# A change to a kernel

A Trainium2 kernel in raw Bass. Each change is traced through the code before it is run; then its result is given, and at the end why.

## The inputs

From the reference program:

~~~python
kernel_name = 'mk_adaln_ffn_d1_seqx_r4_8bed85'
~~~

The reference program's inputs, by name, type and shape:

~~~text
x: float32 [64, 64, 1024]
cond_128: float32 [64, 128]
fside_S_0: float32 [64]
L0_cond_weight: float32 [64, 16, 9]
L0_cond_c_weight: float32 [64, 128]
L0_ffn_gate: float32 [8, 16]
L0_ffn_kernel: float32 [1024, 1024]
L0_ffn_bias: float32 [1024]
L0_ffn_lora_A: float32 [16, 32, 1024]
L0_ffn_lora_B: float32 [16, 1024, 32]
L0_ffn_lora_A_shared: float32 [32, 1024]
L0_ffn_lora_B_shared: float32 [1024, 32]
~~~

## The kernel

This version passes the check below. Parts that the changes do not touch are left out, as marked.

~~~python
import numpy as np
import concourse.bass as bass
from concourse import mybir
from contextlib import ExitStack
F32 = mybir.dt.float32
F32R = mybir.dt.float32r
ALU = mybir.AluOpType
ACT = mybir.ActivationFunctionType
AX = mybir.AxisListType
P = 128
NS, C, L = 64, 64, 1024
D = 1024
G, CG, TAPS = 4, 16, 9
CD = 128
NL, R = 16, 32
NB = 8
SB = NS // NB
J = 8
CH, CL = 4, 4
MB = L // J + 1
HALO = TAPS // 2
KC = 8
R8, RQ = 8, R // 8
STACK = 3 * R
ROWS = STACK + 2
PAD = J - 1
WIN = 2 * J
XM = [0, 17, 33, 49, 66, 82, 98, 114, MB]
XC = len(XM) - 1
XH = 4
XSPLIT = XM[XH]
XLOAD = XSPLIT * J - HALO
# ... lines 33 to 45 stand in the diff
    ctx = ExitStack()
    with ctx:
        def sb(name, shape, dt=F32):
            return ctx.enter_context(nc.sbuf_tensor(name, shape, dt))
        def ps(name, shape):
            return ctx.enter_context(nc.psum_tensor(name, shape, F32))
        def sem(name):
            return ctx.enter_context(nc.semaphore(name))
        def early(*specs):
            with ExitStack() as own:
                return [own.enter_context(nc.sbuf_tensor(*s)) for s in specs]
        w_hi = sb("w_hi", [P, KC, D], F32R)
        w_raw, = early(("w_raw", [P, KC, D], F32))
        w_lo = sb("w_lo", [P, KC, D], F32R)
        y_hi0, y_lo0 = sb("y_hi0", [P, 2, KC, P], F32R), sb("y_lo0", [P, 2, KC, P], F32R)
        z_all, = early(("z_all", [C, WIN, CG, J], F32))
        as_st, bs_st, as_rep, bs_rep = early(("as_st", [P, KC, P], F32R), ("bs_st", [P, D], F32R),
                                             ("as_rep", [P, L], F32), ("bs_rep", [P, R, R], F32))
# ... lines 64 to 81 stand in the diff
            ("w_pad", [C, CG, PAD + TAPS + PAD], F32), ("cond_nat", [NS, CD], F32), ("cw_nat", [C, CD], F32),
            ("cond_t", [CD, NS], F32), ("cw_rep", [P, G, J, CG], F32), ("cbias", [1, C], F32),
            ("bias_rep", [1, G, J, CG], F32), ("ones", [1, NS], F32), ("gate_nat", [NB, NL], F32),
            ("gate_rep", [NB, NL, R8], F32), ("diag", [P, R8], F32))
# ... lines 86 to 93 stand in the diff
        spare = ps("spare", [P, 512])
        rank = ps("rank", [P, 512])
        ident_ready, halo_zero, pad_zero = sem("ident_ready"), sem("halo_zero"), sem("pad_zero")
        cw_in, cond_in, cbias_in, gate_in = sem("cw_in"), sem("cond_in"), sem("cbias_in"), sem("gate_in")
        as_in, bs_in, bias_in, bias_put = sem("as_in"), sem("bs_in"), sem("bias_in"), sem("bias_put")
        x_first = [sem(f"x_first{i}") for i in range(2)]
        kern_in = [sem(f"kern_in{ma}") for ma in range(4)]
        la_in, lb_in = [sem(f"la_in{q}") for q in range(RQ)], sem("lb_in")
        z_done, t_tr, thi_done, tlo_done = sem("z_done"), sem("t_tr"), sem("thi_done"), sem("tlo_done")
        cond_tr, cond_cp, cwrep_done, biasrep_done = sem("cond_tr"), sem("cond_cp"), sem("cwrep_done"), sem("biasrep_done")
        ctx_mm, ctx_done = sem("ctx_mm"), sem("ctx_done")
        gate_cp, gate_tr, diag_done, gmix_done = sem("gate_cp"), sem("gate_tr"), sem("diag_done"), sem("gmix_done")
        bs_turned, bs_hi, bs_lo = sem("bs_turned"), sem("bs_hi"), sem("bs_lo")
        as_hi, as_lo = sem("as_hi"), sem("as_lo")
        bias_split, ones_put = sem("bias_split"), sem("ones_put")
        w_mm, w_sum, whi_done, wlo_done = sem("w_mm"), sem("w_sum"), sem("whi_done"), sem("wlo_done")
# ... lines 110 to 116 stand in the diff
        ax_ready, ax_half, ax_summed = sem("ax_ready"), sem("ax_half"), sem("ax_summed")
        axhi_done, axlo_done = sem("axhi_done"), sem("axlo_done")
        tile_done, main_free = sem("tile_done"), sem("main_free")
        res_in = [sem(f"res_in{g}") for g in range(G)]
        stored = [sem(f"stored{g}") for g in range(G)]
# ... lines 122 to 142 stand in the diff
            at, end = ((0, XLOAD), (XLOAD, L))[half]
            for ch in chs:
                eng.dma_start(x_in[ch * 32:(ch + 1) * 32, :, HALO + at:HALO + end],
                              x_v[ch, 0:32, :, at:end]).then_inc(x_first[half], 16)
# ... lines 147 to 153 stand in the diff
        @block.sync
        def _(sp):
            sp.dma_start(cbias[:, :], cond_bias.rearrange("(a c) -> a c", a=1)).then_inc(cbias_in, 16)
# ... lines 157 to 183 left out
            def store(b, g):
                sp.wait_ge(main_free, b * G + (g + 1))
                put(b, g)
            def put(b, g):
                sp.dma_start(out_t[g, bass.ds(b * SB, SB)], res[:, g, :]).then_inc(stored[g], 16)
            sp.wait_ge(bs_hi, 1)
            sp.wait_ge(bs_lo, 1)
            load_res(0, 0)
# ... lines 192 to 198 stand in the diff
            for oh in range(2):
                for q, part in enumerate((be_hi, be_lo, be_hi)):
                    sp.dma_start(b_cur[q * R:(q + 1) * R, oh * 512:(oh + 1) * 512].bitcast(F32),
                                 part[oh * 64:oh * 64 + R, 0, :].bitcast(F32)).then_inc(b_first, 16)
            sp.wait_ge(be_hid, RQ)
            sp.wait_ge(be_lod, RQ)
            for i, part in enumerate((be_hi, be_lo)):
# ... lines 206 to 245 left out
            for h in range(2):
                sp.wait_ge(main_free, NB * G + h)
                half = slice(h * 512, (h + 1) * 512)
# ... lines 249 to 252 left out
        def _(pool):
            nc.gpsimd.memset(ident[:, :], 0.0).then_inc(ident_ready, 1)
            pool.wait_ge(ident_ready, 1)
            nc.gpsimd.affine_select(out=ident[:, :], in_=ident[:, :], compare_op=ALU.not_equal, fill=1.0,
                                    base=0, pattern=[[-1, P]], channel_multiplier=1).then_inc(ident_ready, 1)
            nc.gpsimd.memset(ones[:, :], 1.0).then_inc(biasrep_done, 1)
            pool.wait_ge(cbias_in, 16)
            nc.gpsimd.tensor_copy(bias_rep[:, :, :, :], cbias[:, :].rearrange("a (g c) -> a g c", g=G)
# ... lines 261 to 286 stand in the diff
                                        ALU.subtract).then_inc(wlo_done, 1)
# ... lines 288 to 294 stand in the diff
                                    ALU.subtract).then_inc(bias_split, 1)
            pool.wait_ge(bias_split, 2)
            w_low(0)
            w_low(1)
# ... lines 299 to 307 stand in the diff
                pool.wait_ge(be_hid, b4 + 1)
                nc.gpsimd.tensor_tensor(be_lo[:, b4, :], be_raw[:, b4, :], be_hi[:, b4, :].bitcast(F32),
                                        ALU.subtract).then_inc(be_lod, 1)
# ... lines 311 to 324 stand in the diff
            x_low(2, 0, 1)
            unit(0, 1)
            with pool.Fori(1, NB - 1) as b:
                unit(b, 0)
                unit(b, 1)
            unit(NB - 1, 0, low=False)
        @block.scalar
        def _(act):
# ... lines 333 to 339 left out
            nc.scalar.activation(cond_t[:, :], rank[:, 0:NS], ACT.Copy).then_inc(cond_cp, 1)
            for w in range(2):
                act.wait_ge(t_tr, w + 1)
# ... lines 343 to 371 stand in the diff
            def a_high(b):
                nc.scalar.activation(a_part(0), a_row(b), ACT.Copy).then_inc(ahi_done, 1)
            def ax_high(u):
                act.wait_ge(ax_ready, u + 1)
                nc.scalar.activation(ax_sum[:, :], rank[R:2 * R, 0:2 * P], ACT.Copy).then_inc(ax_half, 1)
# ... lines 377 to 399 stand in the diff
                nc.scalar.activation(be_hi[:, b4, :], be_raw[:, b4, :], ACT.Copy).then_inc(be_hid, 1)
# ... lines 401 to 410 stand in the diff
                    ax_high(u)
# ... lines 412 to 425 stand in the diff
            unit(0, 1, rank_first=False)
            with act.Fori(1, NB - 1) as b:
                unit(b, 0)
                unit(b, 1)
            unit(NB - 1, 0, low=False)
            unit(NB - 1, 1, y=False, low=False)
        @block.vector
        def _(dve):
            nc.vector.memset(w_pad[:, :, 0:PAD], 0.0).then_inc(pad_zero, 1)
# ... lines 435 to 440 stand in the diff
            dve.wait_ge(cw_in, 16)
            wide = PAD + TAPS + PAD
            nc.vector.tensor_copy(z_all[:, :, :, :], bass.AP(w_pad[:, :, :].tensor, 0, [[CG * wide, C], [1, WIN], [wide, CG], [1, J]])
                                  ).then_inc(z_done, 1)
            dve.wait_ge(cond_cp, 1)
            nc.vector.tensor_copy(cw_rep[:, :, :, :], rank[:, NS:NS + C].rearrange("p (g c) -> p g c", g=G)
# ... lines 447 to 452 stand in the diff
                                        part.bitcast(F32), ALU.subtract).then_inc(tlo_done, 1)
            def x_turn(b, c):
                m0, m1 = XM[c], XM[c + 1]
                blocks = x_in[:, :, :].rearrange("p c (m j) -> p m c j", j=J)[:, m0:m1]
                nc.vector.transpose(x_tr[:, m0:m1, :, :].rearrange("p m n g -> p m (n g)"), blocks).then_inc(xt_done, 1)
            def x_turns(b, c0, c1):
# ... lines 459 to 466 stand in the diff
                u = b * 2 + h
                t, mh = order[i]
                dve.wait_ge(conv_ready, u * CT + (i + 1))
                if not (first and i < 2):
                    dve.wait_ge(y_turned, u * CT + (i - 1))
                term = ctx_all[:, 2 * h + t, bass.ds(b * SB, SB)].unsqueeze(1).broadcast_to([P, 64, SB])
                nc.vector.tensor_tensor(y_add[:, i % 2, :].rearrange("p (m n) -> p m n", n=SB),
                                        conv[i % 2][:, :].rearrange("p (m n) -> p m n", n=SB),
                                        term, ALU.add).then_inc(conv_free, 1)
                if first and i >= 2:
                    dve.wait_ge(y0_lo, i - 1)
                elif not first and isinstance(u, int) and u == 1 and i < 2:
                    dve.wait_ge(y0_lo, i + 3)
                elif not first:
                    dve.wait_ge(ylo_done, u * CT + (i - 1 - CT))
# ... lines 482 to 487 stand in the diff
                nc.vector.tensor_tensor(y_part(y_lo, 0, t, mh), y_stage[:, i % 2, :],
# ... lines 489 to 495 stand in the diff
                dve.wait_ge(kern_in[k // 2], 64)
                dve.wait_ge(w_mm, m + 1)
                nc.vector.tensor_tensor(w_raw[:, k, half], w_bank(m), w_raw[:, k, half], ALU.add).then_inc(w_sum, 1)
            def a_turn(q):
                dve.wait_ge(a_mm, q + 1)
                nc.vector.transpose(a_eff[:, :, :, q * R8:(q + 1) * R8].rearrange("p (h b) k r -> p h k b r", h=2),
                                    a_out(q)).then_inc(a_done, 1)
            def b_turn(s):
                dve.wait_ge(b_mm, s + 1)
# ... lines 505 to 511 stand in the diff
            t_low(0)
            t_low(1)
            x_first_low(0)
            dve.wait_ge(ctx_mm, 1)
            nc.vector.tensor_copy(ctx_all[:, :, :], rank[:, 256:512].rearrange("p (g n) -> p g n", g=G)).then_inc(ctx_done, 1)
            dve.wait_ge(bs_in, 48)
            nc.vector.transpose(bs_t[0:STACK, :].rearrange("r (p o) -> r o p", p=R), bs_rep[0:STACK, :, :]).then_inc(bs_turned, 1)
            dve.wait_ge(diag_done, 1)
            dve.wait_ge(gate_tr, 1)
            nc.vector.tensor_tensor(gmix[:, :, :], diag[:, :].unsqueeze(1).broadcast_to([P, NB, R8]),
                                    spare[:, 0:NB].unsqueeze(2).broadcast_to([P, NB, R8]), ALU.mult).then_inc(gmix_done, 1)
# ... lines 523 to 528 stand in the diff
            y_first_low(1)
            dve.wait_ge(x_first[1], 64)
# ... lines 531 to 543 left out
            y_tile(0, 0, 2, FIRST, first=True)
            y_first_low(2)
            w_add(6)
            w_add(7)
            y_tile(0, 0, 3, FIRST, first=True)
# ... lines 549 to 554 stand in the diff
            w_add(11)
            b_turn(2)
            b_turn(3)
            nc.vector.memset(x_in[:, :, 0:HALO], 0.0).then_inc(halo_zero, 1)
            nc.vector.memset(x_in[:, :, HALO + L:], 0.0).then_inc(halo_zero, 1)
            for m in range(12, 16):
                w_add(m)
            nc.vector.memset(ax_st[STACK:ROWS, :].bitcast(F32), 1.0).then_inc(ones_put, 1)
            y_tile(0, 1, 0)
            y_tile(0, 1, 1)
            def ax_steps(u):
                dve.wait_ge(ax_half, u + 1)
                nc.vector.tensor_tensor(ax_sum[:, :], rank[0:R, 0:2 * P], ax_sum[:, :], ALU.add).then_inc(ax_summed, 1)
                dve.wait_ge(axhi_done, u * 2 + 2)
                nc.vector.tensor_tensor(ax_st[2 * R:STACK, :], ax_sum[:, :],
                                        ax_st[0:R, :].bitcast(F32), ALU.subtract).then_inc(axlo_done, 1)
            def finish(b, g):
# ... lines 572 to 593 stand in the diff
            y_tile(0, 1, 3)
# ... lines 595 to 606 stand in the diff
                dve.wait_ge(tile_done, NB * G + h)
                nc.vector.tensor_tensor(res[:, G - 1, half], main[1][:, half], res[:, G - 1, half],
                                        ALU.add).then_inc(main_free, 1)
        @block.tensor
        def _(pe):
            mm = nc.tensor.matmul
# ... lines 613 to 617 left out
            for w in range(2):
                for s in range(J):
                    last = nc.tensor.transpose(main[0][:, (w * J + s) * C:(w * J + s + 1) * C],
# ... lines 621 to 626 left out
            for g in range(G):
                cols = rank[:, 256 + g * NS:256 + (g + 1) * NS]
                mm(cols, cw_rep[:, g, :, :].rearrange("p j c -> p (j c)"), cond_t[:, :], start=True, stop=False)
                last = mm(cols, bias_rep[:, g, :, :].rearrange("a j c -> a (j c)"), ones[:, :], start=False, stop=True)
            last.then_inc(ctx_mm, 1)
            def convolve(b, h, i, order=ORDER, first=False):
                u = b * 2 + h
                t, mh = order[i]
# ... lines 635 to 641 stand in the diff
                for lhs, rhs in ((t_hi, x_hi), (t_hi, x_lo), (t_lo, x_hi)):
                    if first and rhs is x_lo:
                        pe.wait_ge((x0_lo, x0_pool)[t], mh + 1)
# ... lines 645 to 659 stand in the diff
                else:
                    pe.wait_ge(w_sum, m - 1)
                mm(w_bank(m), as_st[0:STACK, m // 2, :], bs_st[0:STACK, (m % 2) * 512:(m % 2 + 1) * 512],
                   start=True, stop=True).then_inc(w_mm, 1)
            def mix_a(q):
                pe.wait_ge(la_in[q], 16)
                if q < 2:
                    pe.wait_ge(gmix_done, 1)
# ... lines 668 to 678 stand in the diff
                    pe.wait_ge(conv_free, CT)
                    pe.wait_ge(lb_in, 16)
                else:
                    pe.wait_ge(b_turned, s - 1)
                for oh in range(2):
                    last = mm(conv[s % 2][oh * 64:(oh + 1) * 64, :], gmix[:, :, :].rearrange("p b r -> p (b r)"),
                              lb[:, oh, s * 512:(s + 1) * 512], start=True, stop=True)
                last.then_inc(b_mm, 1)
# ... lines 687 to 692 left out
            def lowrank(t, halves=(0, 1)):
                for n in halves:
                    last = mm(main[t][:, n * 512:(n + 1) * 512], ax_st[0:ROWS, t * P:(t + 1) * P],
                              b_half(n), start=False, stop=True)
                last.then_inc(tile_done, 1)
            def with_a(h):
                for k in range(KC):
                    lhs = a_cur[:, k, :, :].rearrange("p a r -> p (a r)")
                    for y in (y_hi, y_lo):
                        last = mm(rank[0:2 * R, 0:2 * P], lhs, y[h][:, :, k, :],
# ... lines 703 to 720 left out
            def chunk(k, tiles=(0, 1)):
                if 0 in tiles:
                    pe.wait_ge(y0_lo, 2 if k < 4 else 4)
# ... lines 724 to 729 stand in the diff
            convolve(0, 0, 2, FIRST, first=True)
            merge(6)
            merge(7)
            chunk(1)
            convolve(0, 0, 3, FIRST, first=True)
# ... lines 735 to 767 left out
            def unit(b, h, y=True, final=False, late=False):
                u = b * 2 + h
                nb, nh = (b, 1) if h == 0 else (b + 1, 0)
                pe.wait_ge(ylo_done, u * CT - 2)
                pe.wait_ge(main_free, u * 2 - 1)
                for k in range(4):
                    dense(h, 0, k)
                pe.wait_ge(ylo_done, u * CT)
                pe.wait_ge(acur_done, b + 1)
# ... lines 777 to 793 stand in the diff
                        for k in range(KC):
                            dense(h, 1, k, (n,))
                        lowrank(1, (n,))
                    return
# ... lines 798 to 809 stand in the diff
            with pe.Fori(1, NB - 1) as b:
                unit(b, 0)
                unit(b, 1)
            unit(NB - 1, 0)
            unit(NB - 1, 1, y=False, final=True)
# ... lines 815 to 829 left out
~~~

## The check

Each version is built for the chip and then run in the instruction-level simulator with its race detector on. The run must end, and the outputs must be finite and agree with the reference within bounds. A version can fail by a data race, a semaphore race, a deadlock, NaN or inf, wrong values, a read of memory that it has not written, or a refusal by the build. The simulator fills memory that was never written with NaN and refuses most reads of bytes that still belong to an earlier tile.

## Change 1, to the kernel above

~~~diff
--- before.py
+++ after.py
@@ -33,13 +33,16 @@
 FIRST = ((0, 0), (1, 0), (0, 1), (1, 1))
 ORDER = ((0, 0), (0, 1), (1, 0), (1, 1))
 CT = 4
+NP = MB // 2
+FT = 6
+SUM, EVEN, ODD = range(3)
 def adaln_ffn(nc, x, cond, cond_bias, conv_w, cond_w, gate, kern, bias,
               lora_a, lora_b, lora_as, lora_bs, out):
     b_scratch = nc.dram_tensor("b_scratch", [2, NB, R, D], F32, kind="Internal").ap()
     x_v = x.rearrange("n (g ch cl) l -> ch (n g) cl l", g=G, ch=CH)
     x_t = x.rearrange("n (g co) l -> g n co l", g=G)
     out_t = out.rearrange("n (g co) l -> g n co l", g=G)
-    kern_v = kern.rearrange("(ma mm jh jl) d -> ma jh mm (jl d)", ma=4, mm=32, jh=4)
+    kern_v = kern.rearrange("(i m e h l) d -> i e h m (l d)", i=2, m=32, e=2, h=4)
     la_v = lora_a.rearrange("n (r q) l -> (n r) q l", q=RQ)
     lb_v = lora_b.rearrange("n (o8 ol) r -> (n o8) (ol r)", o8=R8)
     bias_v = bias.rearrange("(o8 oh ol) -> oh o8 ol", o8=R8, oh=2)
@@ -64,18 +67,20 @@
         y_hi1, y_lo1 = sb("y_hi1", [P, 2, KC, P], F32R), sb("y_lo1", [P, 2, KC, P], F32R)
         bs_t, bias_nat, bias_hi, bias_lo = early(("bs_t", [P, D], F32), ("bias_nat", [16, 64], F32),
                                                  ("bias_hi", [16, 64], F32R), ("bias_lo", [16, 64], F32R))
+        _, t01_raw = early(("res_front3", [P, 2, D], F32), ("t01_raw", [P, G, J, CG], F32))
         _, be_raw = early(("res_front", [P, 2, D], F32), ("be_raw", [P, RQ, 512], F32))
         _, be_lo = early(("res_front2", [P, 2, D], F32), ("be_lo", [P, RQ, 512], F32R))
         res = sb("res", [P, G, D])
         la, = early(("la", [P, RQ, L], F32))
-        be_hi = sb("be_hi", [P, RQ, 512], F32R)
+        be_hi, = early(("be_hi", [P, RQ, 512], F32R))
+        xd_hi, xd_lo = sb("xd_hi", [P, 2, NP, SB], F32R), sb("xd_lo", [P, 2, NP, SB], F32R)
         ax_st, ax_sum = sb("ax_st", [P, 2 * P], F32R), sb("ax_sum", [R, 2 * P])
         a_cur = sb("a_cur", [P, KC, 2, R], F32R)
-        sb("front_rest", [P, D])
+        t01_hi, t01_lo = sb("t01_hi", [P, G, J, CG], F32R), sb("t01_lo", [P, G, J, CG], F32R)
         lb, = early(("lb", [P, 2, 2048], F32))
         x_in = sb("x_in", [P, CL, L + 2 * HALO])
-        x_tr = sb("x_tr", [P, MB, SB, G])
-        x_hi, x_lo = sb("x_hi", [P, 2, MB, SB], F32R), sb("x_lo", [P, 2, MB, SB], F32R)
+        x_tr = sb("x_tr", [P, MB + 1, SB, G])
+        x_hi, x_lo = sb("x_hi", [P, 2, 2, NP + 1, SB], F32R), sb("x_lo", [P, 2, 2, NP + 1, SB], F32R)
         t_hi, t_lo = sb("t_hi", [P, G, WIN, CG], F32R), sb("t_lo", [P, G, WIN, CG], F32R)
         y_add, y_stage = sb("y_add", [P, 2, 512]), sb("y_stage", [P, 2, 512])
         (w_pad, cond_nat, cw_nat, cond_t, cw_rep, cbias, bias_rep, ones, gate_nat, gate_rep, diag) = early(
@@ -86,8 +91,8 @@
         a_eff = sb("a_eff", [P, NB, KC, R])
         b_cur = sb("b_cur", [P, D], F32R)
         ctx_all = sb("ctx_all", [P, G, NS])
-        ident = sb("ident", [P, P])
-        gmix = sb("gmix", [P, NB, R8])
+        ident, gmix = early(("ident", [P, P], F32), ("gmix", [P, NB, R8], F32))
+        xd = sb("xd", [P, NP, SB])
         y_hi, y_lo = (y_hi0, y_hi1), (y_lo0, y_lo1)
         main = [ps(f"main{i}", [P, D]) for i in range(2)]
         conv = [ps(f"conv{i}", [P, 512]) for i in range(2)]
@@ -110,7 +115,8 @@
         a_mm, a_done, b_mm, b_turned = sem("a_mm"), sem("a_done"), sem("b_mm"), sem("b_turned")
         be_hid, be_lod, be_out, b_first = sem("be_hid"), sem("be_lod"), sem("be_out"), sem("b_first")
         x0_hi, x0_lo, x0_pool, y0_lo = sem("x0_hi"), sem("x0_lo"), sem("x0_pool"), sem("y0_lo")
-        x_loaded, xt_done, xhi_done, xlo_done = sem("x_loaded"), sem("xt_done"), sem("xhi_done"), sem("xlo_done")
+        t01_copied, t01_sum, t01_split = sem("t01_copied"), sem("t01_sum"), sem("t01_split")
+        x_loaded, xt_done, xd_done, xhi_done, xlo_done = sem("x_loaded"), sem("xt_done"), sem("xd_done"), sem("xhi_done"), sem("xlo_done")
         conv_ready, conv_free = sem("conv_ready"), sem("conv_free")
         y_turned, yhi_done, ylo_done = sem("y_turned"), sem("yhi_done"), sem("ylo_done")
         ahi_done, acur_done, b_loaded = sem("ahi_done"), sem("acur_done"), sem("b_loaded")
@@ -122,21 +128,33 @@
         block = ctx.enter_context(nc.Block())
         def y_part(y, h, t, mh):
             return y[h][:, t, 4 * mh:4 * mh + 4, :].rearrange("p k s -> p (k s)")
+        def y_parity(y, h, t, e):
+            return y[h][:, t].rearrange("p (i e l) s -> p e i (l s)", i=2, e=2)[:, e]
+        def y_staged(e):
+            return y_stage[:, e, :].rearrange("p (i f) -> p i f", i=2)
+        def x_raw(g, i0=0, i1=NP + 1):
+            return x_tr[:, 2 * i0:2 * i1, :, g].rearrange("p (i e) n -> p e i n", e=2)
+        def x_block(e, i0, g):
+            return x_tr[:, 2 * i0 + e:2 * i0 + e + 2 * NP - 1:2, :, g]
+        def x_half(half):
+            return ((0, XSPLIT // 2), (XSPLIT // 2, NP + 1))[half]
         def x_part(t, half):
-            m0, m1 = ((0, XSPLIT), (XSPLIT, MB))[half]
-            return t[:, m0:m1, :]
+            i0, i1 = x_half(half)
+            return t[:, :, i0:i1, :]
         def a_row(b):
             return a_eff[:, bass.ds(b, 1), :, :].rearrange("p a k (q r) -> p (a k) q r", q=RQ)
         def a_part(i):
             return a_cur[:, :, i, :].rearrange("p k (r q) -> p k q r", q=RQ)
         def b_half(n):
             return b_cur[0:ROWS, :].rearrange("p (oh o8 ol) -> p o8 oh ol", oh=2, o8=R8)[:, 4 * n:4 * n + 4]
-        def ordered(t, jl):
-            return t.rearrange("p (q l) (h m) -> p q l h m", l=2, h=4)[:, :, jl]
-        def natural(t, jl):
-            return t.rearrange("p (q m h l) -> p q h m l", m=32, h=4, l=2)[:, :, :, :, jl]
+        def ordered(t, i, jl):
+            return t.rearrange("p (i e l) (h m) -> p i e l h m", i=2, e=2, h=4)[:, i, :, jl]
+        def natural(t, i, jl):
+            return t.rearrange("p (i m e h l) -> p i e h m l", i=2, m=32, e=2, h=4)[:, i, :, :, :, jl]
         def w_bank(m):
             return (spare, rank)[m % 2][:, :]
+        def f_bank(part):
+            return (conv[0], conv[1], spare)[part][:, :]
         def a_out(q):
             return main[1][:, (q % 2) * 512:(q % 2 + 1) * 512].rearrange("p (b k m) -> p b k m", b=2, m=32)
         def load_first(eng, half, chs):
@@ -147,7 +165,7 @@
         def load_w(eng, ma):
             for jh in range(4):
                 eng.dma_start(w_raw[jh * 32:(jh + 1) * 32, 2 * ma:2 * ma + 2, :].rearrange("m j d -> m (j d)"),
-                              kern_v[ma, jh]).then_inc(kern_in[ma], 16)
+                              kern_v[ma // 2, ma % 2, jh]).then_inc(kern_in[ma], 16)
         def load_shared(eng, q):
             eng.dma_start(as_rep[q * R:(q + 1) * R, :], lora_as).then_inc(as_in, 16)
             eng.dma_start(bs_rep[q * R:(q + 1) * R, :, :], lora_bs.rearrange("(p o) r -> p o r", p=R)).then_inc(bs_in, 16)
@@ -192,7 +210,7 @@
             sp.wait_ge(bias_put, 32)
             load_res(0, 1)
             sp.wait_ge(b_mm, RQ)
-            sp.wait_ge(halo_zero, 4)
+            sp.wait_ge(halo_zero, 5)
             load_x(1)
             sp.wait_ge(be_hid, 1)
             sp.wait_ge(be_lod, 1)
@@ -261,26 +279,38 @@
                                   .unsqueeze(2).broadcast_to([1, G, J, CG])).then_inc(biasrep_done, 1)
             def x_first_low(half):
                 pool.wait_ge(x0_hi, 2 * half + 2)
-                nc.gpsimd.tensor_tensor(x_part(x_lo[:, 1], half), x_part(x_tr[:, :, :, 1], half),
+                nc.gpsimd.tensor_tensor(x_part(x_lo[:, 1], half), x_raw(1, *x_half(half)),
                                         x_part(x_hi[:, 1], half).bitcast(F32), ALU.subtract).then_inc(x0_pool, 1)
             x_first_low(0)
             pool.wait_ge(x0_pool, 1)
-            for jl in range(2):
-                pool.wait_ge(as_hi, jl + 1)
-                nc.gpsimd.tensor_tensor(ordered(as_st[2 * R:STACK], jl), natural(as_rep[2 * R:STACK, :], jl),
-                                        ordered(as_st[2 * R:STACK], jl).bitcast(F32), ALU.subtract).then_inc(as_lo, 1)
+            for n in range(4):
+                i, jl = n // 2, n % 2
+                pool.wait_ge(as_hi, n + 1)
+                nc.gpsimd.tensor_tensor(ordered(as_st[2 * R:STACK], i, jl), natural(as_rep[2 * R:STACK, :], i, jl),
+                                        ordered(as_st[2 * R:STACK], i, jl).bitcast(F32), ALU.subtract).then_inc(as_lo, 1)
             pool.wait_ge(bs_hi, 1)
             nc.gpsimd.tensor_tensor(bs_st[R:2 * R, :], bs_t[R:2 * R, :], bs_st[R:2 * R, :].bitcast(F32),
                                     ALU.subtract).then_inc(bs_lo, 1)
-            def x_low(u, h, t, count=1):
-                pool.wait_ge(xhi_done, u * 2 + (t + 1))
-                nc.gpsimd.tensor_tensor(x_lo[:, t], x_tr[:, :, :, 2 * h + t], x_hi[:, t].bitcast(F32),
-                                        ALU.subtract).then_inc(xlo_done, count)
-            def y_low(u, h, i, order=ORDER):
-                t, mh = order[i]
+            def x_low_second(t):
+                pool.wait_ge(xhi_done, t + 1)
+                nc.gpsimd.tensor_tensor(x_lo[:, t], x_raw(2 + t), x_hi[:, t].bitcast(F32),
+                                        ALU.subtract).then_inc(xlo_done, 1)
+            def x_low(u, h, t):
+                pool.wait_ge(xhi_done, u * 4 + (2 * t - 5))
+                nc.gpsimd.tensor_tensor(xd_lo[:, t], xd[:, :, :], xd_hi[:, t].bitcast(F32), ALU.subtract).then_inc(xlo_done, 1)
+                pool.wait_ge(xhi_done, u * 4 + (2 * t - 4))
+                nc.gpsimd.tensor_tensor(x_lo[:, t, :, 0:NP], x_raw(2 * h + t, 0, NP), x_hi[:, t, :, 0:NP].bitcast(F32),
+                                        ALU.subtract).then_inc(xlo_done, 1)
+            def y_low_second(i):
+                t, mh = ORDER[i]
+                pool.wait_ge(yhi_done, CT + i + 1)
+                nc.gpsimd.tensor_tensor(y_part(y_lo, 1, t, mh), y_stage[:, i % 2, :],
+                                        y_part(y_hi, 1, t, mh).bitcast(F32), ALU.subtract).then_inc(ylo_done, 1)
+            def y_low(u, h, i):
+                t, e = i // 2, i % 2
                 pool.wait_ge(yhi_done, u * CT + (i + 1))
-                nc.gpsimd.tensor_tensor(y_part(y_lo, h, t, mh), y_stage[:, i % 2, :],
-                                        y_part(y_hi, h, t, mh).bitcast(F32), ALU.subtract).then_inc(ylo_done, 1)
+                nc.gpsimd.tensor_tensor(y_parity(y_lo, h, t, e), y_staged(e),
+                                        y_parity(y_hi, h, t, e).bitcast(F32), ALU.subtract).then_inc(ylo_done, 1)
             def w_low(k):
                 pool.wait_ge(whi_done, k + 1)
                 nc.gpsimd.tensor_tensor(w_lo[:, k, :], w_raw[:, k, :], w_hi[:, k, :].bitcast(F32),
@@ -288,7 +318,7 @@
             def a_low(b):
                 pool.wait_ge(ahi_done, b + 1)
                 nc.gpsimd.tensor_tensor(a_part(1), a_row(b), a_part(0).bitcast(F32), ALU.subtract).then_inc(acur_done, 1)
-            pool.wait_ge(as_lo, 2)
+            pool.wait_ge(as_lo, 4)
             pool.wait_ge(bs_lo, 1)
             pool.wait_ge(bias_split, 1)
             nc.gpsimd.tensor_tensor(bias_lo[:, :], bias_nat[:, :], bias_hi[:, :].bitcast(F32),
@@ -299,9 +329,9 @@
             x_first_low(1)
             w_low(2)
             w_low(3)
-            x_low(1, 1, 0, count=3)
+            x_low_second(0)
             w_low(4)
-            x_low(1, 1, 1)
+            x_low_second(1)
             a_low(0)
             w_low(5)
             for b4 in range(RQ):
@@ -311,14 +341,15 @@
             w_low(6)
             w_low(7)
             for i in range(CT):
-                y_low(1, 1, i)
+                y_low_second(i)
             def unit(b, h, y=True, low=True):
                 u = b * 2 + h
                 if y:
-                    for i in range(CT):
-                        y_low(u + 1, 1 - h, i)
-                        if low and i >= 2:
-                            x_low(u + 2, h, i - 2)
+                    for t in range(2):
+                        y_low(u + 1, 1 - h, 2 * t)
+                        y_low(u + 1, 1 - h, 2 * t + 1)
+                        if low:
+                            x_low(u + 2, h, t)
                 if low and h == 1:
                     a_low(b + 1)
             x_low(2, 0, 0)
@@ -343,29 +374,44 @@
                 nc.scalar.activation(t_hi[:, :, w * J:(w + 1) * J, :].rearrange("p g s c -> p s g c"),
                                      main[0][:, w * 512:(w + 1) * 512].rearrange("p (s g c) -> p s g c", s=J, g=G),
                                      ACT.Copy).then_inc(thi_done, 1)
+            nc.scalar.activation(t01_raw[:, :, :, :].rearrange("p g s c -> p s g c"),
+                                 main[0][:, 512:1024].rearrange("p (s g c) -> p s g c", s=J, g=G), ACT.Copy).then_inc(t01_copied, 1)
             act.wait_ge(gate_in, 16)
             nc.scalar.activation(gate_rep[:, :, :], gate_nat[:, :].unsqueeze(2).broadcast_to([NB, NL, R8]),
                                  ACT.Copy).then_inc(gate_cp, 1)
             def x_first_high(half):
                 act.wait_ge(xt_done, (half + 1) * XH)
                 for t in range(2):
-                    nc.scalar.activation(x_part(x_hi[:, t], half), x_part(x_tr[:, :, :, t], half), ACT.Copy).then_inc(x0_hi, 1)
+                    nc.scalar.activation(x_part(x_hi[:, t], half), x_raw(t, *x_half(half)), ACT.Copy).then_inc(x0_hi, 1)
             x_first_high(0)
             act.wait_ge(as_in, 48)
-            for jl in range(2):
-                nc.scalar.activation(ordered(as_st[0:STACK], jl), natural(as_rep[0:STACK, :], jl),
+            for n in range(4):
+                i, jl = n // 2, n % 2
+                nc.scalar.activation(ordered(as_st[0:STACK], i, jl), natural(as_rep[0:STACK, :], i, jl),
                                      ACT.Copy).then_inc(as_hi, 1)
             act.wait_ge(bs_turned, 1)
             nc.scalar.activation(bs_st[0:STACK, :], bs_t[0:STACK, :], ACT.Copy).then_inc(bs_hi, 1)
             act.wait_ge(bias_in, 32)
             nc.scalar.activation(bias_hi[:, :], bias_nat[:, :], ACT.Copy).then_inc(bias_split, 1)
-            def y_high(u, h, i, order=ORDER):
+            def y_high_first(u, i, order):
                 t, mh = order[i]
+                act.wait_ge(y_turned, u * CT + i + 1)
+                nc.scalar.activation(y_part(y_hi, u, t, mh), y_stage[:, i % 2, :], ACT.Copy).then_inc(yhi_done, 1)
+            def y_high(u, h, i):
+                t, e = i // 2, i % 2
                 act.wait_ge(y_turned, u * CT + (i + 1))
-                nc.scalar.activation(y_part(y_hi, h, t, mh), y_stage[:, i % 2, :], ACT.Copy).then_inc(yhi_done, 1)
+                nc.scalar.activation(y_parity(y_hi, h, t, e), y_staged(e), ACT.Copy).then_inc(yhi_done, 1)
             def x_high(u, h, t):
-                act.wait_ge(conv_ready, u * CT + (2 * t + 2 - CT))
-                nc.scalar.activation(x_hi[:, t], x_tr[:, :, :, 2 * h + t], ACT.Copy).then_inc(xhi_done, 1)
+                if isinstance(u, int) and u == 2:
+                    act.wait_ge(conv_ready, 2 * CT)
+                    act.wait_ge(b_first, 96)
+                    act.wait_ge(be_out, 128)
+                else:
+                    act.wait_ge(conv_ready, u * FT + (3 * t - 7))
+                act.wait_ge(xd_done, u * 4 + (2 * t - 7))
+                nc.scalar.activation(xd_hi[:, t], xd[:, :, :], ACT.Copy).then_inc(xhi_done, 1)
+                act.wait_ge(xd_done, u * 4 + (2 * t - 6))
+                nc.scalar.activation(x_hi[:, t, :, 0:NP], x_raw(2 * h + t, 0, NP), ACT.Copy).then_inc(xhi_done, 1)
             def w_high(k):
                 act.wait_ge(w_sum, 2 * k + 2)
                 nc.scalar.activation(w_hi[:, k, :], w_raw[:, k, :], ACT.Copy).then_inc(whi_done, 1)
@@ -377,23 +423,26 @@
                 act.wait_ge(ax_summed, u + 1)
                 for q in range(2):
                     nc.scalar.activation(ax_st[q * R:(q + 1) * R, :], ax_sum[:, :], ACT.Copy).then_inc(axhi_done, 1)
-            def x_high_first(t, count):
+            def x_high_second(t):
                 act.wait_ge(conv_ready, t + 3)
-                nc.scalar.activation(x_hi[:, t], x_tr[:, :, :, 2 + t], ACT.Copy).then_inc(xhi_done, count)
-            y_high(0, 0, 0, FIRST)
-            y_high(0, 0, 1, FIRST)
+                nc.scalar.activation(x_hi[:, t], x_raw(2 + t), ACT.Copy).then_inc(xhi_done, 1)
+            y_high_first(0, 0, FIRST)
+            y_high_first(0, 1, FIRST)
             w_high(0)
             w_high(1)
             x_first_high(1)
             w_high(2)
             act.wait_ge(a_done, RQ)
             a_high(0)
-            y_high(0, 0, 2, FIRST)
+            act.wait_ge(a_mm, RQ)
+            act.wait_ge(t01_sum, 1)
+            nc.scalar.activation(t01_hi[:, :, :, :], t01_raw[:, :, :, :], ACT.Copy).then_inc(t01_split, 1)
+            y_high_first(0, 2, FIRST)
             w_high(3)
-            x_high_first(0, 3)
-            y_high(0, 0, 3, FIRST)
+            x_high_second(0)
+            y_high_first(0, 3, FIRST)
             w_high(4)
-            x_high_first(1, 1)
+            x_high_second(1)
             w_high(5)
             act.wait_ge(b_turned, RQ)
             for b4 in range(RQ):
@@ -401,10 +450,10 @@
             w_high(6)
             w_high(7)
             act.wait_ge(w_mm, 2 * KC)
-            y_high(1, 1, 0)
-            y_high(1, 1, 1)
+            y_high_first(1, 0, ORDER)
+            y_high_first(1, 1, ORDER)
             ax_high(0)
-            y_high(1, 1, 2)
+            y_high_first(1, 2, ORDER)
             def unit(b, h, y=True, low=True, rank_first=True):
                 u = b * 2 + h
                 if rank_first:
@@ -412,14 +461,12 @@
                 if low and h == 1:
                     a_high(b + 1)
                 if y:
-                    for i in range(CT):
-                        y_high(u + 1, 1 - h, i)
-                        if low and i >= 2:
-                            if h == 0 and i == 2:
-                                act.wait_ge(xt_done, b * XC + 2 * XC)
-                            x_high(u + 2, h, i - 2)
-            y_high(1, 1, 3)
-            act.wait_ge(xt_done, 2 * XC)
+                    for t in range(2):
+                        y_high(u + 1, 1 - h, 2 * t)
+                        y_high(u + 1, 1 - h, 2 * t + 1)
+                        if low:
+                            x_high(u + 2, h, t)
+            y_high_first(1, 3, ORDER)
             x_high(2, 0, 0)
             ax_high(1)
             x_high(2, 0, 1)
@@ -435,6 +482,7 @@
             nc.vector.memset(w_pad[:, :, PAD + TAPS:], 0.0).then_inc(pad_zero, 1)
             nc.vector.memset(x_in[:, :, 0:HALO], 0.0).then_inc(halo_zero, 1)
             nc.vector.memset(x_in[:, :, HALO + L:], 0.0).then_inc(halo_zero, 1)
+            nc.vector.memset(x_tr[:, MB:, :, :], 0.0).then_inc(halo_zero, 1)
             dve.wait_ge(ident_ready, 2)
             nc.vector.tensor_reduce(diag[:, :], ident[:, :].rearrange("p (n r) -> p r n", r=R8), AX.X, ALU.add).then_inc(diag_done, 1)
             dve.wait_ge(pad_zero, 2)
@@ -447,6 +495,8 @@
                                   .unsqueeze(2).broadcast_to([P, G, J, CG])).then_inc(cwrep_done, 1)
             def t_low(w):
                 dve.wait_ge(thi_done, w + 1)
+                if w == 1:
+                    dve.wait_ge(t01_copied, 1)
                 part = t_hi[:, :, w * J:(w + 1) * J, :].rearrange("p g s c -> p s g c")
                 nc.vector.tensor_tensor(t_lo[:, :, w * J:(w + 1) * J, :].rearrange("p g s c -> p s g c"),
                                         main[0][:, w * 512:(w + 1) * 512].rearrange("p (s g c) -> p s g c", s=J, g=G),
@@ -459,8 +509,8 @@
                 if c0 == 0:
                     dve.wait_ge(x_loaded, b * 64)
                     if isinstance(b, int) and b == 1:
-                        dve.wait_ge(halo_zero, 4)
-                    dve.wait_ge(xlo_done, b * 4)
+                        dve.wait_ge(halo_zero, 5)
+                    dve.wait_ge(xlo_done, b * 8 - 6)
                 for c in range(c0, c1):
                     x_turn(b, c)
             def y_tile(b, h, i, order=ORDER, first=False):
@@ -482,6 +532,30 @@
                 dve.wait_ge(conv_free, u * CT + (i + 1))
                 nc.vector.transpose(y_stage[:, i % 2, :].rearrange("p (a l n c) -> p a n l c", a=2, l=2, n=SB),
                                     y_add[:, i % 2, :].rearrange("p (a m n) -> p a n m", a=2, n=SB)).then_inc(y_turned, 1)
+            def x_diff(u, b, h, t):
+                g = 2 * h + t
+                dve.wait_ge(xt_done, b * XC + XC)
+                dve.wait_ge(xlo_done, u * 4 + (2 * t - 7))
+                nc.vector.tensor_tensor(xd[:, :, :], x_block(0, 1, g), x_block(1, 0, g), ALU.subtract).then_inc(xd_done, 1)
+                dve.wait_ge(xd_done, u * 4 + (2 * t - 7))
+                nc.vector.tensor_tensor(x_block(0, 0, g), x_block(0, 0, g), x_block(1, 0, g), ALU.subtract).then_inc(xd_done, 1)
+            def y_pair(b, h, t):
+                u = b * 2 + h
+                at = 3 * t - 4
+                term = ctx_all[:, 2 * h + t, bass.ds(b * SB, SB)].unsqueeze(1).broadcast_to([P, NP, SB])
+                dve.wait_ge(conv_ready, u * FT + (at + 1))
+                dve.wait_ge(y_turned, u * CT + 2 * t)
+                nc.vector.tensor_tensor(y_add[:, 1, :].rearrange("p (m n) -> p m n", n=SB),
+                                        f_bank(SUM).rearrange("p (m n) -> p m n", n=SB), term, ALU.add).then_inc(conv_free, 1)
+                for e, part in enumerate((EVEN, ODD)):
+                    dve.wait_ge(conv_ready, u * FT + (at + 2 + e))
+                    dve.wait_ge(conv_free, u * FT + (at + 1 + e))
+                    nc.vector.tensor_tensor(y_add[:, e, :], f_bank(part), y_add[:, 1, :], ALU.add).then_inc(conv_free, 1)
+                for e in range(2):
+                    dve.wait_ge(conv_free, u * FT + (at + 2 + e))
+                    dve.wait_ge(ylo_done, u * CT + (2 * t + e - 5))
+                    nc.vector.transpose(y_stage[:, e, :].rearrange("p (a l n c) -> p a n l c", a=2, l=2, n=SB),
+                                        y_add[:, e, :].rearrange("p (a m n) -> p a n m", a=2, n=SB)).then_inc(y_turned, 1)
             def y_first_low(i):
                 t, mh = FIRST[i]
                 dve.wait_ge(yhi_done, i + 1)
@@ -489,7 +563,7 @@
                                         y_part(y_hi, 0, t, mh).bitcast(F32), ALU.subtract).then_inc(y0_lo, 1)
             def x_first_low(half):
                 dve.wait_ge(x0_hi, 2 * half + 1)
-                nc.vector.tensor_tensor(x_part(x_lo[:, 0], half), x_part(x_tr[:, :, :, 0], half),
+                nc.vector.tensor_tensor(x_part(x_lo[:, 0], half), x_raw(0, *x_half(half)),
                                         x_part(x_hi[:, 0], half).bitcast(F32), ALU.subtract).then_inc(x0_lo, 1)
             def w_add(m):
                 k, half = m // 2, slice((m % 2) * 512, (m % 2 + 1) * 512)
@@ -505,7 +579,7 @@
                 nc.vector.transpose(
                     be_raw[:, :, :].rearrange("p b (o i) -> p i b o", o=R8)[:, s * 16:(s + 1) * 16],
                     conv[s % 2][:, :].rearrange("p (i r) -> p i r", r=R)).then_inc(b_turned, 1)
-            dve.wait_ge(halo_zero, 2)
+            dve.wait_ge(halo_zero, 3)
             dve.wait_ge(x_first[0], 64)
             for c in range(XH):
                 x_turn(0, c)
@@ -523,6 +597,9 @@
             dve.wait_ge(ctx_done, 1)
             y_tile(0, 0, 0, FIRST, first=True)
             y_tile(0, 0, 1, FIRST, first=True)
+            nc.vector.tensor_tensor(t01_raw[:, :, :, :].rearrange("p g s c -> p s g c"),
+                                    main[0][:, 0:512].rearrange("p (s g c) -> p s g c", s=J, g=G),
+                                    t01_raw[:, :, :, :].rearrange("p g s c -> p s g c"), ALU.add).then_inc(t01_sum, 1)
             w_add(0)
             w_add(1)
             y_first_low(0)
@@ -549,6 +626,10 @@
             w_add(8)
             w_add(9)
             y_first_low(3)
+            dve.wait_ge(t01_split, 1)
+            nc.vector.tensor_tensor(t01_lo[:, :, :, :], t01_raw[:, :, :, :], t01_hi[:, :, :, :].bitcast(F32),
+                                    ALU.subtract).then_inc(t01_split, 1)
+            dve.wait_ge(t01_split, 2)
             b_turn(0)
             b_turn(1)
             w_add(10)
@@ -572,22 +653,23 @@
                 dve.wait_ge(tile_done, b * G + (g + 1))
                 dve.wait_ge(res_in[g], b * 16 + 16)
                 nc.vector.tensor_tensor(res[:, g, :], main[g % 2][:, :], res[:, g, :], ALU.add).then_inc(main_free, 1)
-            def unit(b, h, y=True, turn=True):
+            def unit(b, h, y=True, turn=True, begun=False):
                 u = b * 2 + h
-                ax_steps(u)
                 nb, nh = (b, 1) if h == 0 else (b + 1, 0)
+                if not begun:
+                    ax_steps(u)
                 if y:
-                    y_tile(nb, nh, 0)
+                    y_pair(nb, nh, 0)
                 if turn and h == 0:
-                    x_turns(b + 1, 0, 4)
+                    x_turns(b + 1, 0, XC)
+                finish(b, 2 * h)
+                if turn:
+                    x_diff(u + 2, b + 1, h, 0)
                 if y:
-                    y_tile(nb, nh, 1)
-                if turn and h == 0:
-                    x_turns(b + 1, 4, XC)
-                finish(b, 2 * h)
+                    y_pair(nb, nh, 1)
+                if turn:
+                    x_diff(u + 2, b + 1, h, 1)
                 if y:
-                    y_tile(nb, nh, 2)
-                    y_tile(nb, nh, 3)
                     finish(b, 2 * h + 1)
             ax_steps(0)
             y_tile(0, 1, 2)
@@ -595,12 +677,15 @@
             finish(0, 0)
             finish(0, 1)
             x_turns(1, 0, XC)
-            unit(0, 1)
+            x_diff(2, 1, 0, 0)
+            ax_steps(1)
+            x_diff(2, 1, 0, 1)
+            unit(0, 1, begun=True)
             with dve.Fori(1, NB - 1) as b:
                 unit(b, 0)
                 unit(b, 1)
             unit(NB - 1, 0, turn=False)
-            unit(NB - 1, 1, y=False)
+            unit(NB - 1, 1, y=False, turn=False)
             dve.wait_ge(res_in[G - 1], NB * 16)
             for h in range(2):
                 half = slice(h * 512, (h + 1) * 512)
@@ -635,7 +720,7 @@
                 if first:
                     pe.wait_ge(x0_hi, 2 * mh + (t + 1))
                 else:
-                    pe.wait_ge(xlo_done, u * 2 + (t + 1))
+                    pe.wait_ge(xlo_done, t + 1)
                 if not (first and i < 2):
                     pe.wait_ge(conv_free, u * CT + (i - 1))
                 n = 0
@@ -645,15 +730,37 @@
                     if first and lhs is t_lo:
                         pe.wait_ge(tlo_done, 2)
                     for w in range(2):
-                        rows = slice(mh * 64 + w, mh * 64 + w + 64)
                         at = J - J * w
-                        last = mm(conv[i % 2][:, :], lhs[:, 2 * h + t, at:at + J, :].rearrange("p s c -> p (s c)"),
-                                  rhs[:, t, rows, :].rearrange("p m n -> p (m n)"), start=n == 0, stop=n == 5)
-                        n += 1
+                        for e in range(2):
+                            i0 = mh * 32 + (e + w) // 2
+                            last = mm(conv[i % 2][:, e * 256:(e + 1) * 256],
+                                      lhs[:, 2 * h + t, at:at + J, :].rearrange("p s c -> p (s c)"),
+                                      rhs[:, t, (e + w) % 2, i0:i0 + 32, :].rearrange("p m n -> p (m n)"),
+                                      start=n == 0, stop=n == 11)
+                            n += 1
                 last.then_inc(conv_ready, 1)
+            def fast(b, h, t):
+                u = b * 2 + h
+                g = 2 * h + t
+                taps = [(tt[:, g, at:at + J, :].rearrange("p s c -> p (s c)"), tl[:, g, at:at + J, :].rearrange("p s c -> p (s c)"))
+                        for tt, tl, at in ((t01_hi, t01_lo, 0), (t_hi, t_lo, J), (t_hi, t_lo, 0))]
+                blocks = [tuple(v.rearrange("p m n -> p (m n)") for v in pair)
+                          for pair in ((x_hi[:, t, 1, 0:NP, :], x_lo[:, t, 1, 0:NP, :]),
+                                       (x_hi[:, t, 0, 0:NP, :], x_lo[:, t, 0, 0:NP, :]), (xd_hi[:, t], xd_lo[:, t]))]
+                pe.wait_ge(xlo_done, u * 4 + (2 * t - 4))
+                if isinstance(u, int) and u == 2 and t == 0:
+                    pe.wait_ge(conv_free, 2 * CT)
+                    pe.wait_ge(t01_split, 2)
+                for part in (SUM, EVEN, ODD):
+                    if not (isinstance(u, int) and u == 2 and t == 0):
+                        pe.wait_ge(conv_free, u * FT + (3 * t - 6 + part))
+                    (t_h, t_l), (x_h, x_l) = taps[part], blocks[part]
+                    mm(f_bank(part), t_h, x_h, start=True, stop=False)
+                    mm(f_bank(part), t_h, x_l, start=False, stop=False)
+                    mm(f_bank(part), t_l, x_h, start=False, stop=True).then_inc(conv_ready, 1)
             def merge(m):
                 if m < 2:
-                    pe.wait_ge(as_lo, 2)
+                    pe.wait_ge(as_lo, 4)
                     pe.wait_ge(bs_lo, 1)
                     pe.wait_ge(gmix_done, 1)
                     pe.wait_ge(ctx_done, 1)
@@ -668,11 +775,12 @@
                 else:
                     pe.wait_ge(a_done, q - 1)
                 for bh in range(2):
-                    for jh in range(4):
-                        last = mm(a_out(q)[jh * 32:(jh + 1) * 32, bh].rearrange("p k m -> p (k m)"),
-                                  gmix[:, bh * 4:bh * 4 + 4, :].rearrange("p b r -> p (b r)"),
-                                  la[:, q, :].rearrange("p (a m h l) -> p a l m h", a=4, m=32, h=4)[:, :, :, :, jh],
-                                  start=True, stop=True)
+                    for i in range(2):
+                        for jh in range(4):
+                            last = mm(a_out(q)[jh * 32:(jh + 1) * 32, bh, 4 * i:4 * i + 4].rearrange("p k m -> p (k m)"),
+                                      gmix[:, bh * 4:bh * 4 + 4, :].rearrange("p b r -> p (b r)"),
+                                      la[:, q, :].rearrange("p (i m e h l) -> p i e l m h", i=2, m=32, e=2, h=4)[:, i, :, :, :, jh],
+                                      start=True, stop=True)
                 last.then_inc(a_mm, 1)
             def mix_b(s):
                 if s < 2:
@@ -724,6 +832,7 @@
                     pe.wait_ge(wlo_done, k + 1)
                 for t in tiles:
                     dense(0, t, k)
+            pe.wait_ge(t01_sum, 1)
             chunk(0, (0,))
             pe.wait_ge(a_done, RQ)
             chunk(0, (1,))
@@ -777,17 +886,13 @@
                 pe.wait_ge(ax_summed, u)
                 with_a(h)
                 if y and not late:
-                    convolve(nb, nh, 0)
+                    fast(nb, nh, 0)
                 for k in range(4, KC):
                     dense(h, 0, k)
-                if y and late:
-                    convolve(nb, nh, 0)
                 pe.wait_ge(axlo_done, u + 1)
                 if not (isinstance(b, int) and b == 0):
                     pe.wait_ge(b_loaded, b * 48)
                 lowrank(0)
-                if y:
-                    convolve(nb, nh, 1)
                 pe.wait_ge(main_free, u * 2)
                 if final:
                     for n in range(2):
@@ -798,12 +903,12 @@
                 for k in range(3):
                     dense(h, 1, k)
                 if y:
-                    convolve(nb, nh, 2)
-                for k in range(3, 6):
+                    fast(nb, nh, 0 if late else 1)
+                for k in range(3, 5):
                     dense(h, 1, k)
-                if y:
-                    convolve(nb, nh, 3)
-                for k in range(6, KC):
+                if y and late:
+                    fast(nb, nh, 1)
+                for k in range(5, KC):
                     dense(h, 1, k)
                 lowrank(1)
             unit(0, 1, late=True)
~~~

### Trace

1. Hunks in order.
   - Constants `NP=64`, `FT=6`, three parts; `kern_v` regrouped as (i m e h l).
   - Allocation: `t01_raw` 8 KiB into `res`; `be_hi` becomes early, `xd_hi`/`xd_lo` take its place; `front_rest` becomes `t01_hi`/`t01_lo`; `x_tr` gains a row; `x_hi`/`x_lo` split by parity; `ident`/`gmix` become early under `xd`.
   - Semaphores `t01_copied`, `t01_sum`, `t01_split`, `xd_done`. Helpers for parity views; `f_bank` = conv[0], conv[1], spare.
   - `load_w` indices; SP waits `halo_zero` 5.
   - Pool: four `as_st` pieces, new `x_low`, `y_low`.
   - Scalar: t01 copy and rounding, new `x_high`, `y_high`.
   - Vector: a third early memset on `halo_zero`, `x_diff`, `y_pair`, t01 sum and split, new unit order.
   - Tensor: `convolve` with 12 matmuls, `fast`, finer `mix_a`, new unit order.

2. Does it fit? In bytes per partition: w_hi and w_lo 65536, four y buffers 32768, res 16384, the `la` region 8192+2048+2048+4096=16384, x_in 16512, x_tr 16640, x_hi+x_lo 16640, t_hi+t_lo 8192, y_add+y_stage 8192, a_eff 8192, b_cur 4096, ctx_all 1024, xd 2048. The sum is 212608. The Trainium skill's SBUF page gives 224 KiB less 16 KiB of scratch, about 208 KiB. It fits by about 200 bytes. The early groups stay under what follows: `la` is exactly 16384, and w_pad through diag is 7968 against a_eff's 8192.

3. Is the algebra right? The old form gives block m as T[J]·x[m] + T[0]·x[m+1]. `x_block(0,1)` is rows 2..128, `x_block(1,0)` rows 1..127, `x_block(0,0)` rows 0..126, 64 each. SUM = (T0+TJ)·x[2i+1], EVEN = TJ·(x[2i]-x[2i+1]), ODD = T0·(x[2i+2]-x[2i+1]). SUM+EVEN and SUM+ODD are the even and odd outputs. The lists `taps` and `blocks` agree with that order. The first difference reads the even rows before the second overwrites them, with `xd_done` waited between.

4. Do the layouts agree? A position is 512i+16m+8e+2h+l. `kern_v[ma // 2, ma % 2, jh]` puts it at partition 32h+m, k=4i+2e+l. `ordered`/`natural` and `mix_a` (`4 * i:4 * i + 4`, free dims e,l,m) give the same. The transposes yield partition 32h+m and free (a,l,n,c). In `y_pair`, a is i, and `y_parity` stores it at (i,e,l); in `y_tile`, a is e because `convolve` puts parity e in columns e*256, and k=4mh+2e+l. These match.

5. In `convolve`, can a single `start=n == 0` serve both column halves? n=0 writes e=0 and n=1 writes e=1 without a start. The PSUM page says the first start clears the bits of the whole bank in the written quadrants, so n=1 finds clear bits and overwrites. The halves are disjoint columns. The idiom is sound. Pair indices reach 33+31=64 below 65, and the first half needs at most 32, which split 33 covers.

6. Is row 129 written before it is read? `x_raw` of the second half covers row 129. `nc.vector.memset(x_tr[:, MB:, :, :], 0.0)` writes it and Vector waits `halo_zero` 3 before any `x_turn`; Scalar reads after `xt_done`. Two later memsets make 5, the count now waited on.

7. The t01 chain. Scalar reads main[0]'s second bank while Vector's `t_low(0)` reads the first; `t_low(1)` waits `t01_copied`, so no bank is shared. The sum then reads the first bank, and `pe.wait_ge(t01_sum, 1)` holds `chunk(0, (0,))`. `t01_hi` lies in the `la` bytes: `act.wait_ge(a_mm, RQ)` closes that. `t01_raw` lies under `be_raw`: Vector waits `t01_split` 2 before `b_turn(0)`, after Scalar's read. Vector's wait for `t01_split` follows `y_first_low(3)`, which already needs a later Scalar instruction, so no cycle.

8. Who last used the bytes of `xd_hi` and `xd_lo`? `be_hi`, 8192 bytes, read by DMAs. Scalar waits `b_first` 96 (six printed DMAs) and `be_out` 128. The lines that increment `be_out` are left out, so 128 cannot be confirmed there. Pool's own reads of `be_hi` precede on its queue, are counted by `be_lod`, and are awaited by SP before the scratch stores. `xd` covers `ident` and `gmix`; their last matmul reads come no later than `b_mm` 4, which Vector waited for in `b_turn(3)`.

9. Counts for x. `xhi_done` and `xlo_done` are 2 after the second half-batch. u=2: pieces 3,4 for t=0 and 5,6 for t=1; `x_low` waits 3,4,5,6. `fast` waits 4 and 6. u=3 starts at 7, and its first `x_diff` needs `xlo_done` 5, the `xd_lo` of u=2, t=1. `x_turns(b)` needs 8b-6: 2 for b=1, 10 for b=2, the end of u=3. A middle u=6: `fast` waits 20 and 22, and the total after u=6 is 22. `x_high` waits `conv_ready` 6u+3t-7: 11 for u=3, t=0, which is 8 plus the three parts of u=2, t=0.

10. Counts for the banks. `conv_free` is 8 before u=2. For u=2, t=1 the waits are 9, 10, 11, exactly the reads of SUM, EVEN, ODD in t=0. For u=3, t=0 they are 12, 13, 14; t=1 of u=2 supplies those. Is `spare` free for the first ODD? Its last `w_add` precedes the tile that gives `conv_free` 8.
   In `y_pair`, `y_add[:, 1]` holds SUM+term, is read for e=0, then overwritten by e=1 after a wait. Its next write waits `y_turned`. `y_stage` waits `ylo_done` 3 and 4 at u=2, the last users of each slot, then 5 and 6 for t=1.

11. Can the start-up lock? Vector: `x_turns(1)`, `x_diff(2,1,0,0)`, `ax_steps(1)`, `x_diff(2,1,0,1)`. Scalar's `x_high(2,0,0)` needs `xd_done` 1 and 2, both from the first `x_diff`. `ax_high(1)` then needs Tensor's `with_a`, which with `late=True` comes before any `fast`. The second `x_diff` needs `xlo_done` 3 from Pool's `x_low(2,0,0)`. Tensor's first `fast` comes after `main_free` 2, from both `finish` calls already done. All close.

12. A middle unit u. `fast(u+1,0)` needs `xlo_done` 4u, made in unit u-1. `y_pair(u+1,0)` follows, then `finish`, which frees main for `fast(u+1,1)`. `x_diff(u+2,1)` needs `xlo_done` 4u+3, from Pool's `x_low(u+2,0)`, after `y_low(u+1,1)`; these need only `y_pair(u+1,0)` and `x_diff(u+2,0)`. The second `finish` needs `lowrank(1)`, after `fast(u+1,1)`. No cycle. The last units drop `x_diff` and `x_low` together (`turn=False`, `low=False`).

13. Are operands legal? Each Vector add has one PSUM input; all start at partition 0; Pool touches only SBUF. Matmul moving operands are 512 contiguous elements or three free dims. The stepped slices of `x_block` give equal shapes; builder support for them is not shown.
   Does the in-place write to g=2h+1 meet Scalar's read of g=2h? The bytes are disjoint, though interleaved.

14. Weighing up: no fault found. The riskiest access is Scalar's first write of `xd_hi` over `be_hi` while DMAs may read it; `act.wait_ge(b_first, 96)` and `act.wait_ge(be_out, 128)` close it, provided the unprinted stores total 128. The space margin of about 200 bytes comes second. The forecast is that it passes.

Verdict before the run: it passes the check (chance of passing: 80 in 100).

### Result

The version passed the check. It also gave the right result on a Trainium2 chip.

## Why change 1 passed

A near version deadlocked:

~~~text
DeadlockException: Deadlock detected!
simulate(): machine quiescent with 5 timeline(s) still parked — deadlock:
  The program has branches, so an instruction said to be still to come may never run.
  Core 0: DVE is stuck at I-1298 (EventSemaphore, just before kernel.py:539): xt_done (Sem163) is 64 and must be >= 72. Everything found on this core that adds to it has run; DVE I-1078 (StreamTranspose, kernel.py:507) is the last in program order.
[cut]
~~~

From that version to this one:

~~~diff
--- before.py
+++ after.py
@@ -686,5 +686,5 @@
                 unit(b, 1)
             unit(NB - 1, 0, turn=False)
-            unit(NB - 1, 1, y=False)
+            unit(NB - 1, 1, y=False, turn=False)
             dve.wait_ge(res_in[G - 1], NB * 16)
             for h in range(2):
~~~

The place that could most easily have broken is Vector's last unit. In the earlier kernel `turn` mattered only under `if turn and h == 0`, so `unit(NB - 1, 1, y=False)` turned no blocks. The change adds two calls under plain `if turn:`, namely `x_diff(u + 2, b + 1, h, 0)` and the same with 1, and these also run for h=1.

With b=7 and h=1 the first call is `x_diff(17, 8, 1, 0)`. It waits `xt_done` at `b * XC + XC` = 8·8+8 = 72. Eight batches of XC=8 turns give only 64, and no ninth batch exists. The near version's message shows exactly this pair: `xt_done` is 64 and must be >= 72, with every instruction found that adds to it already run. Vector then never reaches the closing adds into `main_free`, on which the printed SP tail waits.

`unit(NB - 1, 1, y=False, turn=False)` skips both calls. The last call that remains is for batch 7, from `unit(b, 1)` with b=6. It needs 7·8+8 = 64, which is met. The deciding rule comes from the code and the message: a wait's value must not exceed what all increments reach. The result covers the rest only as far as the run shows.

The trace in hindsight. The forecast was right. Step 12 decided it with "The last units drop `x_diff` and `x_low` together (`turn=False`, `low=False`)". It named the right argument but did not compute the 72 against 64.

Step 13 is false where it says "Matmul moving operands are 512 contiguous elements or three free dims". Those of `convolve` now hold 32·8 = 256 contiguous elements, and those of `fast` hold 512. Step 12 is false where it says of `finish` that it "frees main for `fast(u+1,1)`". `fast` writes `conv[0]`, `conv[1]` and `spare` and waits on `conv_free`; Tensor's `main_free` waits in unit u, for 2u-1 and 2u, are met by the `finish` calls before that unit. The absence of a cycle does not rest on that sentence. The other counts hold on recount, the sum of 212608 bytes included.

Step 8 rested on the left-out increments of `be_out`, and step 13 on the builder taking the stepped slices. The passing run settles both for this kernel.

To carry over. When work is newly put under an existing flag of an unrolled tail unit, evaluate that flag at every tail call, defaults included. Compare the last wait with the total its semaphore can reach.
